# A change to a kernel

A Trainium2 kernel in raw Bass. Each change is traced through the code before it is run; then its result is given, and at the end why.

## The inputs

From the reference program:

~~~python
kernel_name = 'mk_audio_tower_d1_tok_audfeat512_r4_853c15'
~~~

The reference program's inputs, by name, type and shape:

~~~text
x: float32 [8, 64, 1000]
L0_tok_W1: float32 [202, 808]
L0_tok_b1: float32 [808]
L0_tok_W2: float32 [808, 128]
L0_tok_b2: float32 [128]
L0_attn_A: float32 [32, 32]
L0_attn_B: float32 [32, 128]
L0_attn_C: float32 [128, 32]
L0_attn_D: float32 [128]
L0_attn_log_dt: float32 [128]
L0_attn_W_out: float32 [128, 128]
L0_attn_b_out: float32 [128]
L0_ffn_Wuz: float32 [256, 128]
L0_ffn_buz: float32 [256]
L0_ffn_Wwz: float32 [256, 256]
L0_ffn_bwz: float32 [256]
L0_ffn_Wur: float32 [256, 128]
L0_ffn_bur: float32 [256]
L0_ffn_Wwr: float32 [256, 256]
L0_ffn_bwr: float32 [256]
L0_ffn_Wu: float32 [256, 128]
L0_ffn_bu: float32 [256]
L0_ffn_Ww: float32 [256, 256]
L0_ffn_bw: float32 [256]
L0_ffn_Wo: float32 [128, 256]
L0_ffn_bo: float32 [128]
~~~

## The kernel

This version passes the check below. Parts that the changes do not touch are left out, as marked.

~~~python
from contextlib import ExitStack
import concourse.bass as bass
from concourse import mybir
ALU = mybir.AluOpType
ACT = mybir.ActivationFunctionType
F32 = mybir.dt.float32
BF16 = mybir.dt.bfloat16
F16 = mybir.dt.float16
U32 = mybir.dt.uint32
AX = mybir.AxisListType.X
HALF_PI = 1.5707963267948966
TINY = 1e-30
TINY_POWER = 1e-34
EPS = 1e-5
NEWTON = 40
WARM = 14
EARLY = 9
XT_PIECE, SKIP_PIECE = 4, 6
SQRT_PIECE, ATAN_PIECE = 4, 2
# ... lines 20 to 31 stand in the diff
    NB, NC, LEN = x.shape
    KP = dft.shape[0]
    PATCH = 2 * KP
    NS = LEN // PATCH
    NF = PATCH // 2 + 1
    T = NC * NS
    NT = T * NB
    HID = W1.shape[1]
    DM = W2.shape[1]
    N = A.shape[0]
    H = Wwz.shape[0]
    KH = H // 128
    CH = 16
    CT = CH * NB
    NCH = T // CH
    MC = -(-HID // 128)
    ML = HID - 128 * (MC - 1)
    NP = 4
    CP = NC // NP
    PT = CP * NS * NB
    HT = PT // 2
    QS = (-(-PT // CT) + 1) // 2, (PT // CT) // 2
    NG = 2 * NP
    GM = QS[0] * CT
    S0 = -(-NS // 2)
    assert CT == 128 and DM == 128 and KH == 2 and CP * NB == 128 and PT % CT == 0 and HT <= 512 and H == 256
    with ExitStack() as ctx:
        def sb(name, shape, dt=F32):
            return ctx.enter_context(nc.sbuf_tensor(name, shape, dt))
        def sem(name):
            return ctx.enter_context(nc.semaphore(name))
# ... lines 63 to 65 left out
        ident_bf = sb("ident_bf", [128, 128], BF16)
# ... lines 67 to 80 left out
        W2_sb = sb("W2_sb", [128, MC, DM])
# ... lines 82 to 84 left out
        bsum = sb("bsum", [128, 3 * KH])
        gbias = sb("gbias", [128, 3 * KH])
# ... lines 87 to 104 left out
        WDT = sb("WDT", [128, DM])
# ... lines 106 to 126 left out
        states = sb("states", [128, CT])
        wnat = sb("wnat", [128, 3, KH, H])
        wunat = sb("wunat", [128, 3, KH, DM])
        wonat = sb("wonat", [DM, H])
        wT = sb("wT", [128, 3, KH * H])
        wres = sb("wres", [128, 3, KH * H])
        w_first = sb("w_first", [128, 3, KH, H], F16)
        w_rest = sb("w_rest", [128, 2, 3, KH, H], BF16)
        WuT = sb("WuT", [128, 3 * KH, 128])
        WoT = sb("WoT", [128, KH, DM])
        h2 = sb("h2", [128, DM])
        stats2 = sb("stats2", [128, 6])
        mv2 = sb("mv2", [128, 2])
        vare2 = sb("vare2", [128, 1])
# ... lines 141 to 149 stand in the diff
        zgate = sb("zgate", [128, SW])
        coef = sb("coef", [128, SW, 2])
        addend = sb("addend", [128, SW, 2])
        h_hi = sb("h_hi", [128, SW, 2], F16)
        h_lo = sb("h_lo", [128, SW], F16)
        hseq = sb("hseq", [128, CH, SW, 2])
        rh = sb("rh", [128, SW])
        rh_hi = sb("rh_hi", [128, SW], F16)
        rh_lo = sb("rh_lo", [128, SW], F16)
        hchunk = sb("hchunk", [128, KH, CH, NB])
        logit = sb("logit", [128, DM])
        tanh_o = sb("tanh_o", [128, DM])
        sig_o = sb("sig_o", [128, DM])
        res = sb("res", [128, DM])
        ps = ctx.enter_context(nc.psum_tensor("ps", [128, 8, 512], F32))
        def bank(i, p=128, w=512):
            return ps[0:p, i, 0:w]
        def ps_patT(k, g, h):
            return bank(k + (4 if (g, h) == (0, 1) else 0), KP)
        def ps_re(g, h):
            return bank(6 if (g, h) == (0, 1) else 2, NF, HT)
        def ps_im(g, h):
# ... lines 172 to 181 stand in the diff
        tok_in = sem("tok_in")
        rows_in = sem("rows_in")
        dt_in = sem("dt_in")
        a_in = sem("a_in")
        ssm_in = sem("ssm_in")
        gru_in = sem("gru_in")
        consts = sem("consts")
        pool_passed = sem("pool_passed")
        dve_passed = sem("dve_passed")
# ... lines 191 to 221 left out
        gelu_done = sem("gelu_done")
        out_psum = sem("out_psum")
        out_read = sem("out_read")
# ... lines 225 to 239 left out
        s_psum = sem("s_psum")
        s_done = sem("s_done")
        p_psum = sem("p_psum")
        h2_done = sem("h2_done")
        st2_done = sem("st2_done")
        mv2_done = sem("mv2_done")
        h2_stored = sem("h2_stored")
        ve2_done = sem("ve2_done")
        rstd2_done = sem("rstd2_done")
# ... lines 249 to 257 stand in the diff
        r_psum = sem("r_psum")
        z_psum = sem("z_psum")
        c_psum = sem("c_psum")
        r_done = sem("r_done")
        z_done = sem("z_done")
        c_done = sem("c_done")
        rh_hi_done = sem("rh_hi_done")
        rh_full = sem("rh_full")
        rh_lo_done = sem("rh_lo_done")
# ... lines 267 to 279 left out
        def patches(h):
            s0, s1 = (0, S0) if h == 0 else (S0, NS)
            return s0, s1, slice(128 * s0, 128 * s1)
        def group(n):
            return PT * (n // 2) + (n % 2) * GM, QS[n % 2]
        def msize(m):
            return 128 if m < MC - 1 else ML
        def gate_cols(m):
            return slice(m * NB, (m + 1) * NB)
        HALVES = 2 * NEWTON
        def blocked(n, m, slot):
            if slot == 1 and (n % 2 or n >= NG - 2 or m not in (1, 2, 3)):
# ... lines 292 to 299 left out
        for n in range(NG):
            for m in range(MC):
# ... lines 302 to 311 left out
        def newton_bank(i):
            at = [key[0] for key, j in SLOTS.items() if j == i]
            b = 2 if at and (at[0] % 2) else 7
            return bank(b, N, N), bank(b, N, 2 * N)
        OUT_T = out.rearrange("b t d -> t b d")
        def split_weights(eng, ops, g):
            src, rest, done = wT[:, g, :], wres[:, g, :], wp_done[g]
            part = [w.rearrange("p k h -> p (k h)") for w in (w_first[:, g], w_rest[:, 0, g], w_rest[:, 1, g])]
            eng.wait_ge(wT_done, g + 1)
            ops.tensor_scalar(part[0], src, W_CLAMP, -W_CLAMP, ALU.min, ALU.max).then_inc(done, 1)
            eng.wait_ge(done, 1)
            ops.tensor_tensor(rest, src, part[0], ALU.subtract).then_inc(done, 1)
            eng.wait_ge(done, 2)
            ops.tensor_copy(part[1], rest).then_inc(done, 1)
            eng.wait_ge(done, 3)
            ops.tensor_tensor(part[2], rest, part[1], ALU.subtract).then_inc(done, 1)
        def scan(v, dst):
            return v.tensor_tensor_scan(out=dst, data0=coef[:].rearrange("p s i -> p (s i)"),
                                        data1=addend[:].rearrange("p s i -> p (s i)"), initial=0.0,
# ... lines 331 to 333 left out
        def _(sp):
# ... lines 335 to 348 left out
            sp.dma_start(W2_sb[:, 0:MC - 1, :],
                         W2[0:128 * (MC - 1), :].rearrange("(m p) d -> p m d", p=128)).then_inc(tok_in, 16)
            sp.dma_start(W2_sb[0:ML, MC - 1, :], W2[128 * (MC - 1):HID, :]).then_inc(tok_in, 16)
# ... lines 352 to 362 left out
        def _(pool):
# ... lines 364 to 366 left out
            pool.affine_select(out=ident[:], in_=ident[:], compare_op=ALU.not_equal, fill=1.0, base=0,
                               pattern=[[-1, 128]], channel_multiplier=1).then_inc(consts, 1)
            pool.memset(ones_row[:], 1.0).then_inc(consts, 1)
            pool.memset(ones_sq[:], 1.0).then_inc(consts, 1)
            pool.memset(expo_ln[:], -0.5).then_inc(consts, 1)
            for z in (XY[:].rearrange("p a n -> p (a n)"), Dn[:], negMT[:], AbarT[:], states[:]):
                pool.memset(z, 0.0).then_inc(consts, 1)
            pool.memset(coef[:].rearrange("p a n -> p (a n)"), 0.0).then_inc(consts, 1)
            pool.memset(addend[:].rearrange("p a n -> p (a n)"), 0.0).then_inc(consts, 1)
# ... lines 376 to 381 stand in the diff
            pool.tensor_scalar(eye2[:], ident[:, 0:N], 2.0, None, ALU.mult).then_inc(bf_ident, 1)
            pool.dma_start(bias_rows[0:MC - 1, :],
                           b1[0:128 * (MC - 1)].rearrange("(m p) -> m p", p=128)).then_inc(rows_in, 16)
            pool.dma_start(bias_rows[MC - 1:MC, 0:ML],
                           b1[128 * (MC - 1):HID].rearrange("(m p) -> m p", m=1)).then_inc(rows_in, 16)
            for i, v in enumerate((bur, buz, bu, bwr, bwz, bw)):
                r = MC + KH * i
                pool.dma_start(bias_rows[r:r + KH, :],
                               v.rearrange("(m p) -> m p", p=128)).then_inc(rows_in, 16)
# ... lines 391 to 396 left out
            def fold(g):
                for h in range(2):
                    pool.wait_ge(atan_done, 2 * g + h + 1)
                    pool.tensor_tensor(half_of(neghalf[:, g, :], h), half_of(absim[:, g, :], h),
                                       half_of(neghalf[:, g, :], h), ALU.subtract).then_inc(fold_done, 1)
            def tok_head(n):
                nq = group(n)[1]
                pool.wait_ge(mv_done, n + 1)
                pool.tensor_scalar(var_eps[:, 0:nq], mv[:, 0:nq, 1], EPS, None, ALU.add).then_inc(ve_done, 1)
                pool.wait_ge(ve_done, n + 1)
                pool.tensor_tensor(rstd[:, 0:nq], var_eps[:, 0:nq], expo_ln[:, 0:nq], ALU.pow).then_inc(rstd_done, 1)
                if n:
                    pool.wait_ge(y0_read, n)
                pool.wait_ge(out_read, n + 1)
# ... lines 411 to 431 stand in the diff
                pool.tensor_scalar(vare2[:], mv2[:, 1:2], EPS, None, ALU.add).then_inc(ve2_done, 1)
                pool.wait_ge(ve2_done, c + 1)
                pool.tensor_tensor(rstd2[:], vare2[:], expo_ln[:, 0:1], ALU.pow).then_inc(rstd2_done, 1)
                pool.tensor_copy(hres[:, bass.ds(c * DM, DM)], h2[:]).then_inc(h2_stored, 1)
            def copy_states(c, half):
                s0 = half * (CH // 2)
                pool.wait_ge(h_full, CH * c + s0 + CH // 2)
                pool.sem_inc(pool_passed, 1)
                pool.tensor_copy(hchunk[:, :, s0:s0 + CH // 2].rearrange("p k t b -> p t k b"),
                                 hseq[:, s0:s0 + CH // 2, :, 1].rearrange("p t (k b) -> p t k b", k=KH)
                                 ).then_inc(hchunk_done, 1)
            def result(c, first):
                pool.wait_ge(tanho_done, c + 1)
                pool.sem_inc(pool_passed, 1)
                pool.tensor_scalar(sig_o[:], tanh_o[:], 0.5, 0.5, ALU.mult, ALU.add).then_inc(sigo_done, 1)
                if not first:
                    pool.wait_ge(out_dma, 16 * c)
                pool.wait_ge(sigo_done, c + 1)
                pool.sem_inc(pool_passed, 1)
                pool.tensor_tensor(res[:], sig_o[:], hres[:, bass.ds(c * DM, DM)],
                                   ALU.add).then_inc(res_done, 1)
# ... lines 453 to 472 stand in the diff
            for n in range(1, NG):
                g = (n + 1) // 2
                if n % 2 and g < NP:
                    tangent(g)
                if n == NG - 1:
                    post(0)
                tok_head(n - 1)
                if n % 2 and g < NP:
# ... lines 481 to 488 stand in the diff
            for c in range(2, NCH - 1):
                body(c, False, False)
            body(NCH - 1, False, True)
            copy_states(NCH - 1, 1)
            result(NCH - 1, False)
        @block.scalar
        def _(act):
            a = nc.scalar
            act.dma_start(dtrow[:], log_dt.rearrange("(a d) -> a d", a=1)).then_inc(dt_in, 16)
# ... lines 498 to 529 left out
            def newton(i):
                ps_nt, ps_nx = newton_bank(i)
                if i % 2 == 0:
                    act.wait_ge(nt_psum, i // 2 + 1)
                    a.activation(Dn[0:N, :], ps_nt, ACT.Copy).then_inc(dn_done, 1)
                else:
                    act.wait_ge(nx_psum, i // 2 + 1)
                    a.activation(XY[0:N].rearrange("p a n -> p (a n)"), ps_nx, ACT.Copy).then_inc(xy_done, 1)
            for h in range(2):
# ... lines 539 to 545 stand in the diff
            for h in range(2):
                abs_re(0, h)
                square_re(0, h)
                square_im(0, h)
                abs_im(0, h)
            newton(0)
            magnitude(0)
            newton(1)
            load_table(1, ACT.Arctan)
            newton(2)
            act.wait_ge(su_pe, 3)
            a.activation(WoutT[:], bank(5)[:, 0:128], ACT.Copy).then_inc(su_act, 1)
            a.activation(b2_bc[:], bank(2)[:, 0:DM], ACT.Copy)
            a.activation(bout_bc[:], bank(2)[:, DM:2 * DM], ACT.Copy).then_inc(su_act, 1)
            a.activation(bo_bc[:], bank(2)[:, 2 * DM:3 * DM], ACT.Copy).then_inc(su_act, 1)
# ... lines 561 to 566 left out
            a.activation(biasT[:], bank(4)[:, 0:32], ACT.Copy).then_inc(su_act, 1)
            copy_patches(1, 1)
            def ssm_tanh(c, k):
                act.wait_ge(s_psum, CH * c + k + 1)
                k1 = k % (CH // 2)
                a.activation(states[0:N, k * NB:(k + 1) * NB], ps_s[k // (CH // 2)][:, k1 * NB:(k1 + 1) * NB],
                             ACT.Tanh).then_inc(s_done, 1)
            def copy_weights(i):
                act.wait_ge(su_pe, 4 + i)
                if i < 3:
                    a.activation(wT[:, i, :], bank(WEIGHT_BANKS[i]), ACT.Copy,
                                 scale=W_SCALE * (0.5 if i == 2 else 1.0)).then_inc(wT_done, 1)
                elif i == 3:
                    a.activation(WuT[:, 0:4, :].rearrange("p a d -> p (a d)"), bank(WEIGHT_BANKS[3]), ACT.Copy,
                                 scale=G_SCALE).then_inc(wT_done, 1)
                else:
                    b = WEIGHT_BANKS[4]
                    a.activation(WuT[:, 4:6, :].rearrange("p a d -> p (a d)"), ps[:, b, 0:256], ACT.Copy,
                                 scale=G_SCALE)
                    a.activation(WoT[:].rearrange("p a d -> p (a d)"), ps[:, b, 256:512], ACT.Copy,
                                 scale=1.0 / H_SCALE).then_inc(wT_done, 1)
            def copy_xT(n):
                t0, nq = group(n)
                act.wait_ge(xT_psum, n + 1)
                a.activation(xlnT[:, t0:t0 + nq * CT], ps_row[:, 0:nq * CT], ACT.Copy).then_inc(xT_copied, 1)
# ... lines 592 to 605 stand in the diff
                if (n, m, slot) in SCANS:
                    k = SCANS[n, m, slot]
                    ssm_tanh(k // CH, k % CH)
            for n in range(NG):
                nt = group(n)[1] * CT
                g = n // 2 + 1
                for m in range(MC):
                    p = MC * n + m
                    k = msize(m)
                    serial(n, m, 0)
                    act.wait_ge(hid_psum, p + 1)
                    a.activation(hid[0:k, p % 2, 0:nt], ps_hid[p % 2][0:k, 0:nt], ACT.Gelu,
# ... lines 618 to 626 stand in the diff
                        copy_xT(n - 1)
                    if n % 2 == 0 and g < NP:
                        if m == 1:
                            abs_re(g, 0)
                        if m == 2:
                            square_re(g, 0)
                            square_im(g, 0)
                            abs_im(g, 0)
                        if m == 3:
# ... lines 636 to 640 left out
                        if m == SQRT_PIECE:
                            magnitude(g)
                    if n % 2 == 1 and g < NP and m == ATAN_PIECE:
                        arctangent(g)
                    if n % 2 == 1 and g + 1 < NP and m in (4, 6):
                        copy_patches(g + 1, m // 2 - 2)
                    if (n, m) in WEIGHTS_AT:
                        copy_weights(WEIGHTS_AT[n, m])
                    if (n, m + 1) == SCAN_FROM:
# ... lines 650 to 674 stand in the diff
            body(0, False, True, True, True)
            for c in range(1, NCH - 3):
                body(c, True, True, True, True)
            body(NCH - 3, True, True, True, False)
            body(NCH - 2, True, True, False, False)
            body(NCH - 1, True, False, False, False)
            act.wait_ge(logit_done, NCH)
            a.activation(tanh_o[:], logit[:], ACT.Tanh, scale=0.5).then_inc(tanho_done, 1)
        @block.vector
        def _(dve):
# ... lines 685 to 716 left out
            def angle(g):
                dve.wait_ge(sign_done, g + 1)
                for h in range(2):
                    dve.wait_ge(fold_done, 2 * g + h + 1)
                    last = v.scalar_tensor_tensor(
# ... lines 722 to 724 left out
                last.then_inc(ang_done, 1)
            for h in range(2):
                copy_patches(0, h)
            dve.wait_ge(su_act, 1)
            v.tensor_scalar(dtrow[:], dtrow[:], 1e-4, 1.0, ALU.max, ALU.min).then_inc(su_dve, 1)
            dve.wait_ge(su_dve, 1)
            v.reduce_sum(dtsum[:], dtrow[:], AX).then_inc(su_dve, 1)
            dve.wait_ge(a_in, 16)
            v.transpose(AT[:], A_sb[:]).then_inc(su_dve, 1)
            read_spectra(0, 0)
            dve.wait_ge(su_act, 2)
# ... lines 736 to 742 stand in the diff
            dve.wait_ge(su_dve, 6)
            v.tensor_tensor(sq[:], Mt[:, 0, :], Mt[:, 0, :], ALU.mult).then_inc(su_dve, 1)
            v.tensor_scalar(negMT[0:N, :], Mt[:, 0, :], -1.0, None, ALU.mult).then_inc(su_dve, 1)
            dve.wait_ge(su_dve, 8)
            v.reduce_sum(sqsum[:], sq[:], AX).then_inc(su_dve, 1)
            add_power(0, 0)
            dve.wait_ge(sq_psum, 1)
            v.reciprocal(scale0[:], bank(5)[0:N, 0:1]).then_inc(su_dve, 1)
            dve.wait_ge(su_dve, 10)
# ... lines 752 to 767 left out
            v.tensor_tensor(bsum[:], biasT[:, MC:MC + 3 * KH], biasT[:, MC + 3 * KH:MC + 6 * KH],
                            ALU.add).then_inc(su_dve, 1)
            dve.wait_ge(su_dve, 14)
            v.tensor_scalar(gbias[:], bsum[:], G_SCALE, None, ALU.mult).then_inc(su_dve, 1)
# ... lines 772 to 777 left out
            def add_rows(n):
# ... lines 779 to 783 left out
                for q in range(nq):
                    last = v.tensor_tensor(h1[:, q, :], ps_out[:, q * DM:(q + 1) * DM], b2_bc[:], ALU.add)
                last.then_inc(out_read, 1)
            def moments(n):
                nq = group(n)[1]
                dve.wait_ge(out_read, n + 1)
                for q in range(nq):
                    last = v.bn_stats(stats[:, q, :], h1[:, q, :])
                last.then_inc(st_done, 1)
                dve.wait_ge(st_done, n + 1)
                for q in range(nq):
                    last = v.bn_aggr(mv[:, q, :], stats[:, q, :])
                last.then_inc(mv_done, 1)
            def norm(n):
                dve.wait_ge(rstd_done, n + 1)
                for q in range(group(n)[1]):
                    last = v.tensor_scalar(xln[:, q, :], h1[:, q, :], mv[:, q, 0:1], rstd[:, q:q + 1],
                                           ALU.subtract, ALU.mult)
                last.then_inc(xln_done, 1)
            def post_h2(c, first):
                dve.wait_ge(p_psum, c + 1)
                if not first:
                    dve.wait_ge(h2_stored, c)
                v.tensor_tensor(h2[:], ps_p, hres[:, bass.ds(c * DM, DM)], ALU.add).then_inc(h2_done, 1)
# ... lines 808 to 810 left out
            def post_aggr(c):
                dve.wait_ge(st2_done, c + 1)
                dve.sem_inc(dve_passed, 1)
                v.bn_aggr(mv2[:], stats2[:]).then_inc(mv2_done, 1)
            def post_norm(c):
                dve.wait_ge(rstd2_done, c + 1)
                v.tensor_scalar(x2[:], h2[:], mv2[:, 0:1], rstd2[:, 0:1], ALU.subtract,
                                ALU.mult).then_inc(x2_done, 1)
            def discretize():
                dve.wait_ge(xy_done, NEWTON)
                v.scalar_tensor_tensor(out=AbarT[0:N, :], in0=XY[0:N, 1, :], scalar=2.0, in1=eye[0:N, :],
                                       op0=ALU.mult, op1=ALU.subtract).then_inc(bar_done, 1)
                dve.wait_ge(b_psum, 1)
                v.tensor_scalar(BbarT[:], bank(0)[:, 0:N], dtcol[:, 0:1], None, ALU.mult).then_inc(bar_done, 1)
            for n in range(NG):
                g = n // 2 + 1
                if n == NG - 1:
# ... lines 828 to 849 left out
                if n == NG - 2:
# ... lines 851 to 854 left out
                if n == NG - 2:
# ... lines 856 to 860 left out
            add_rows(NG - 1)
            def body(c, first, last):
                for j in range(CH):
                    t = CH * c + j
                    h_prev = hseq[:, (j - 1) % CH, :, 1]
                    dve.wait_ge(r_done, t + 1)
                    v.scalar_tensor_tensor(out=rh_hi[:], in0=tanh_r[:], scalar=1.0, in1=h_prev,
                                           op0=ALU.add, op1=ALU.mult).then_inc(rh_hi_done, 1)
                    v.scalar_tensor_tensor(out=rh[:], in0=tanh_r[:], scalar=1.0, in1=h_prev,
                                           op0=ALU.add, op1=ALU.mult).then_inc(rh_full, 1)
                    dve.wait_ge(rh_full, t + 1)
                    v.tensor_tensor(rh_lo[:], rh[:], rh_hi[:], ALU.subtract).then_inc(rh_lo_done, 1)
                    dve.wait_ge(z_done, t + 1)
                    v.tensor_scalar(zgate[:], tanh_z[:], 0.5, 0.5, ALU.mult, ALU.add).then_inc(zg_done, 1)
                    v.tensor_scalar(coef[:, :, 1], tanh_z[:], -0.5 * H_SCALE, 0.5 * H_SCALE, ALU.mult,
# ... lines 876 to 883 stand in the diff
                    if not first and j == CH // 2:
                        dve.wait_ge(hchunk_done, 2 * c)
                    scan(v, hseq[:, j].rearrange("p s i -> p (s i)")).then_inc(h_full, 1)
                    dve.wait_ge(h_full, t + 1)
                    v.tensor_tensor(h_lo[:], hseq[:, j, :, 1], h_hi[:, :, 1],
                                    ALU.subtract).then_inc(h_lo_done, 1)
                    if first and j == 0:
                        moments(NG - 1)
                    if first and j == LAST_ROWS_AT - 1:
                        norm(NG - 1)
                    if first and j == LAST_ROWS_AT + 3:
                        residual(NG - 1)
                    if not last and j == 0:
                        post_h2(c + 1, False)
                    if not last and j == 1:
                        post_stats(c + 1)
                    if not last and j == 2:
                        post_aggr(c + 1)
                    if not last and j == NORM_AT:
                        post_norm(c + 1)
                    if not first and j == LOGIT_AT:
# ... lines 905 to 913 left out
        def _(pe):
            mm, tr = nc.tensor.matmul, nc.tensor.transpose
            def transposes(g, h):
                s0, s1, cols = patches(h)
# ... lines 918 to 922 left out
                for k in range(2):
                    for sg in range(s0, s1):
                        n0 = sg * PATCH + k * KP
                        last = tr(ps_patT(k, g, h)[:, (sg - s0) * 128:(sg - s0 + 1) * 128],
                                  x_sb[:, g, n0:n0 + KP], ident[:])
                last.then_inc(patT_psum, 1)
            def spectra(g, h):
# ... lines 930 to 937 left out
                for part, dst in ((0, ps_re(g, h)), (1, ps_im(g, h))):
                    for k in range(2):
                        v = patT[:, k, :].rearrange("p (s b c) -> p c s b", s=NS, b=NB)
                        last = mm(dst, dft_sb[:, k, part, :], v[:, h * (CP // 2):(h + 1) * (CP // 2)],
                                  start=k == 0, stop=k == 1)
                last.then_inc(spec_psum, 1)
            def wait_newton(i):
                pe.wait_ge(xy_done if i % 2 else dn_done, i // 2 + 1)
            def newton(i):
# ... lines 947 to 949 left out
                if i % 2 == 0:
                    mm(ps_nt, eye2[:], eye[:], start=True, stop=False)
                    mm(ps_nt, negMT[:], XY[:, 0, :], start=False, stop=True).then_inc(nt_psum, 1)
                else:
                    mm(ps_nx[:, 0:N], XY[:, 1, :], Dn[:], start=True, stop=True)
                    mm(ps_nx[:, N:2 * N], Dn[:], XY[:, 1, :], start=True, stop=True).then_inc(nx_psum, 1)
            pe.wait_ge(consts, 1)
            for _ in range(WARM):
                tr(bank(6)[:, 0:128], ident[:], ident[:])
            for h in range(2):
# ... lines 960 to 966 stand in the diff
            mm(bank(5)[0:N, 0:1], ones_sq[:], sqsum[:], start=True, stop=True).then_inc(sq_psum, 1)
            transposes(1, 0)
            pe.wait_ge(ssm_in, 16 * 7)
            pe.wait_ge(re_read, 1)
            mm(bank(2)[:, 0:3 * DM], ones_row[:], vec_rows[:].rearrange("p a d -> p (a d)"),
               start=True, stop=True).then_inc(su_pe, 1)
            pe.wait_ge(su_dve, 11)
            tr(bank(5)[:, 0:128], Wout_sb[:], ident[:]).then_inc(su_pe, 1)
            pe.wait_ge(im_read, 2)
# ... lines 976 to 978 left out
            tr(bank(4)[:, 0:32], bias_rows[:], ident[0:32, 0:32]).then_inc(bias_psum, 1)
            transposes(1, 1)
            pe.wait_ge(su_act, 6)
            def ssm_input(c, half):
                mm(ps_s[half], BbarT[:], xlnT[:, bass.ds(c * CT + half * (CT // 2), CT // 2)], start=True,
                   stop=False, skip_group_check=True)
            def ssm_step(c, k, first=False):
                if not first:
                    pe.wait_ge(s_done, CH * c + k)
                k0, k1 = (k - 1) % CH, k % (CH // 2)
                mm(ps_s[k // (CH // 2)][:, k1 * NB:(k1 + 1) * NB], AbarT[:], states[:, k0 * NB:(k0 + 1) * NB],
                   start=False, stop=(k1 == CH // 2 - 1), skip_group_check=True).then_inc(s_psum, 1)
# ... lines 991 to 1009 stand in the diff
                    pe.wait_ge(gru_in, 16 * 7)
                    pe.wait_ge(su_dve, 15)
                    pe.wait_ge(re_read, 2 * NP)
                    pe.wait_ge(im_read, 2 * NP)
                if i >= 2:
                    pe.wait_ge(wT_done, i - 1)
                if i < 3:
                    for k in range(KH):
                        for m in range(KH):
                            last = tr(bank(b)[:, k * H + m * 128:k * H + (m + 1) * 128],
                                      wnat[:, i, m, k * 128:(k + 1) * 128], ident[:])
                elif i == 3:
                    for u in range(4):
                        last = tr(bank(b)[:, u * 128:(u + 1) * 128], wunat[:, u // 2, u % 2, :], ident[:])
                else:
                    for u in range(4, 6):
                        tr(bank(b)[:, (u - 4) * 128:(u - 3) * 128], wunat[:, u // 2, u % 2, :], ident[:])
                    for k in range(KH):
                        last = tr(bank(b)[:, 256 + k * 128:384 + k * 128], wonat[:, k * 128:(k + 1) * 128],
                                  ident[:])
                last.then_inc(su_pe, 1)
# ... lines 1031 to 1051 left out
            def up(n, m, half):
                t0, nq = group(n)
                p = MC * n + m
                k = msize(m)
                feats = (magT, angT)[half]
                last = mm(ps_hid[p % 2][0:k, 0:nq * CT], W1_sb[:, half, m * 128:m * 128 + k],
                          feats[:, t0:t0 + nq * CT], start=half == 0, stop=half == 1)
                if half == 1:
                    last.then_inc(hid_psum, 1)
            def down(n, m):
                nq = group(n)[1]
                p = MC * n + m
                k = msize(m)
                if m == 0 and n:
                    pe.wait_ge(out_read, n)
                pe.wait_ge(gelu_done, p + 1)
                for q in range(nq):
                    last = mm(ps_out[:, q * DM:(q + 1) * DM], hid[0:k, p % 2, q * 128:(q + 1) * 128],
                              W2_sb[0:k, m, :], start=(m == 0 and q == 0), stop=(m == MC - 1),
                              skip_group_check=True)
                if m == MC - 1:
                    last.then_inc(out_psum, 1)
            def transpose_x(n):
# ... lines 1075 to 1077 left out
                for q in range(group(n)[1]):
                    last = tr(ps_row[:, q * 128:(q + 1) * 128], xln[:, q, :], ident[:])
                last.then_inc(xT_psum, 1)
            def skip(n):
                t0, nq = group(n)
                pe.wait_ge(xT_copied, n + 1)
                for q in range(nq):
                    last = mm(ps_row[:, q * DM:(q + 1) * DM], xlnT[:, t0 + q * CT:t0 + (q + 1) * CT], WDT[:],
                              start=(q == 0), stop=(q == nq - 1), skip_group_check=True)
                last.then_inc(y0_psum, 1)
            pe.wait_ge(su_dve, 13)
            for n in range(NG):
                g = n // 2 + 1
                shared = n % 2 == 0 and n < NG - 2 and n > 0
                if n % 2 == 0:
                    pe.wait_ge(ang_done, n // 2 + 1)
                for m in range(MC):
# ... lines 1095 to 1100 left out
                        if m == 0 and n:
                            wait_newton(SLOTS[n, 0, 0] - 1)
                        spectra(g, m // 2)
                    if n and m == XT_PIECE:
                        if shared:
                            wait_newton(SLOTS[n, m, 0])
                        transpose_x(n - 1)
                    if n and m == SKIP_PIECE:
                        if shared:
                            wait_newton(SLOTS[n, m - 1, 2])
# ... lines 1111 to 1119 stand in the diff
                        transpose_weights(WEIGHTS_AT[(n, m + 1) if m < MC - 1 else (n + 1, 0)])
                    serial(n, m, 1)
                    if m:
                        down(n, m - 1)
                    elif n:
                        down(n - 1, MC - 1)
                    serial(n, m, 2)
                    if (n, m + 1) == SCAN_FROM:
                        pe.wait_ge(xy_done, NEWTON)
# ... lines 1129 to 1151 stand in the diff
                if k == 0:
                    pe.wait_ge(hchunk_done, 2 * c + 2)
                last = mm(ps_o, hchunk[:, k].rearrange("p t b -> p (t b)"), WoT[:, k, :],
                          start=k == 0, stop=k == KH - 1)
                if k == KH - 1:
                    last.then_inc(o_psum, 1)
            ssm_out(1, False)
            ssm_input(2, 0)
            ssm_input(2, 1)
# ... lines 1161 to 1199 stand in the diff
                        transpose_x(NG - 1)
                    if not out_before and j == LAST_ROWS_AT + 2:
                        skip(NG - 1)
                    if out_before and j in (OUT_AT, OUT_AT + 1):
                        output_product(c - 1, j - OUT_AT)
# ... lines 1205 to 1211 stand in the diff
                        ssm_out(c + 2, False)
            body(0, False, True, True, True)
            for c in range(1, NCH - 3):
                body(c, True, True, True, True)
            body(NCH - 3, True, True, True, False)
            body(NCH - 2, True, True, False, False)
            body(NCH - 1, True, False, False, False)
            output_product(NCH - 1, 0)
            output_product(NCH - 1, 1)
# ... lines 1221 to 1233 left out
    both = np.stack([cos, sin], axis=1).reshape(2, _PATCH // 2, 2, _PATCH // 2 + 1)
# ... lines 1235 to 1253 left out
~~~

## The check

Each version is built for the chip and then run in the instruction-level simulator with its race detector on. The run must end, and the outputs must be finite and agree with the reference within bounds. A version can fail by a data race, a semaphore race, a deadlock, NaN or inf, wrong values, a read of memory that it has not written, or a refusal by the build. The simulator fills memory that was never written with NaN and refuses most reads of bytes that still belong to an earlier tile.

## Change 1, to the kernel above

~~~diff
--- before.py
+++ after.py
@@ -20,12 +20,12 @@
 SCAN_FROM = 5, 4
 WEIGHTS_AT = {(5, 4): 0, (5, 5): 1, (5, 6): 2, (6, 0): 3, (6, 1): 4}
 WEIGHT_BANKS = (1, 2, 1, 2, 1)
-FIRST_GATES = {1: (0,), 2: (1,), 3: (2,), 4: (3,), 5: (4, 5)}
 W_SCALE = 2.0 ** 8
 H_SCALE = 2.0 ** 14
 G_SCALE = W_SCALE * H_SCALE
 W_CLAMP = 60000.0
 OUT_AT, NORM_AT, TRANSPOSE_AT, LOGIT_AT, GATES_AT = 2, 4, 5, 6, 7
+SEED_AT = 1
 LAST_ROWS_AT = 2
 def audio_tower(nc, x, W1, b1, W2, b2, A, Bm, C, D, log_dt, W_out, b_out,
                 Wuz, buz, Wwz, bwz, Wur, bur, Wwr, bwr, Wu, bu, Ww, bw, Wo, bo, dft, out):
@@ -141,9 +141,7 @@
         rstd2 = sb("rstd2", [128, 1])
         x2 = sb("x2", [128, DM])
         x2T = sb("x2T", [128, CT])
-        gin = sb("gin", [128, CH, 3, KH * NB])
-        gparts = sb("gparts", [128, 3, CH, 3, KH * NB], BF16)
-        gres = sb("gres", [128, CH // 2, KH * NB])
+        zeros = sb("zeros", [128, CT])
         SW = KH * NB
         tanh_r = sb("tanh_r", [128, SW])
         tanh_z = sb("tanh_z", [128, SW])
@@ -172,10 +170,9 @@
             return bank(7 if (g, h) == (0, 1) else 3, NF, HT)
         ps_hid = [bank(4), bank(5)]
         ps_out, ps_row = bank(6), bank(7)
-        ps_gate = [bank(4 + g, 128, SW) for g in range(3)]
+        ps_gate = [ps[:, 4 + g, :].rearrange("p (q m t b) -> p q m t b", q=2, m=KH, t=CH) for g in range(3)]
         ps_s = [bank(0, N, CT // 2), bank(3, N, CT // 2)]
         ps_p = bank(2, 128, CT)
-        ps_x = [bank(1, 128, CT), ps_p]
         ps_o = bank(7, 128, DM)
         x_in = [sem(f"x_in{g}") for g in range(NP)]
         dft_in = sem("dft_in")
@@ -249,9 +246,8 @@
         x2_done = sem("x2_done")
         x2T_psum = sem("x2T_psum")
         x2T_done = sem("x2T_done")
-        gx_psum = sem("gx_psum")
-        gin_done = sem("gin_done")
-        gp_chain = sem("gp_chain")
+        bits_set = sem("bits_set")
+        seed_done = sem("seed_done")
         h_hi_done = sem("h_hi_done")
         h_full = sem("h_full")
         h_lo_done = sem("h_lo_done")
@@ -376,6 +372,7 @@
             pool.memset(hseq[:].rearrange("p a b n -> p (a b n)"), 0.0).then_inc(consts, 1)
             pool.memset(h_hi[:].rearrange("p a n -> p (a n)"), 0.0).then_inc(consts, 1)
             pool.memset(h_lo[:], 0.0).then_inc(consts, 1)
+            pool.memset(zeros[:], 0.0).then_inc(consts, 1)
             pool.wait_ge(consts, 1)
             pool.tensor_copy(ident_bf[:], ident[:]).then_inc(bf_ident, 1)
             pool.tensor_copy(eye[:], ident[:, 0:N]).then_inc(bf_ident, 1)
@@ -411,21 +408,6 @@
                 for q in range(nq):
                     last = pool.tensor_tensor(h1b[:, q, :], h1[:, q, :], bout_bc[:], ALU.add)
                 last.then_inc(h1b_done, 1)
-            def split(c, half, g):
-                s0 = half * (CH // 2)
-                base = 24 * c + 12 * half + 4 * g
-                src = gin[:, s0:s0 + CH // 2, g, :]
-                part = [gparts[:, i, s0:s0 + CH // 2, g, :] for i in range(3)]
-                pool.wait_ge(gin_done, 6 * c + 2 * g + 2)
-                pool.sem_inc(pool_passed, 1)
-                pool.tensor_copy(part[0], src).then_inc(gp_chain, 1)
-                pool.wait_ge(gp_chain, base + 1)
-                pool.tensor_tensor(gres[:], src, part[0], ALU.subtract).then_inc(gp_chain, 1)
-                pool.wait_ge(gp_chain, base + 2)
-                pool.sem_inc(pool_passed, 1)
-                pool.tensor_copy(part[1], gres[:]).then_inc(gp_chain, 1)
-                pool.wait_ge(gp_chain, base + 3)
-                pool.tensor_tensor(part[2], gres[:], part[1], ALU.subtract).then_inc(gp_chain, 1)
             def post(c):
                 pool.wait_ge(mv2_done, c + 1)
                 pool.sem_inc(pool_passed, 1)
@@ -453,20 +435,12 @@
             def body(c, first, last, first_store=False):
                 if not first:
                     copy_states(c - 1, 1)
-                    pool.wait_ge(c_psum, CH * c)
-                split(c, 1, 0)
-                split(c, 1, 1)
                 if not last:
                     post(c + 1)
-                split(c, 1, 2)
                 if not first:
                     result(c - 1, first_store)
                     pool.wait_ge(o_psum, c)
                 copy_states(c, 0)
-                if not last:
-                    pool.wait_ge(c_psum, CH * c + CH // 2)
-                    for g in range(3):
-                        split(c + 1, 0, g)
             tangent(0)
             fold(0)
             pool.wait_ge(su_act, 5)
@@ -481,8 +455,6 @@
                     fold(g)
                 if n == NG - 3:
                     split_weights(pool, pool, 0)
-            for g in range(3):
-                split(0, 0, g)
             tok_head(NG - 1)
             body(0, True, False)
             body(1, False, False, True)
@@ -539,7 +511,7 @@
                 copy_patches(0, h)
             act.wait_ge(dt_in, 16)
             a.activation(dtrow[:], dtrow[:], ACT.Exp).then_inc(su_act, 1)
-            act.wait_ge(consts, 14)
+            act.wait_ge(consts, 15)
             load_table(0, ACT.Sqrt)
             act.wait_ge(su_pe, 1)
             a.activation(dtcol[:], bank(5)[:, 0:1], ACT.Copy, scale=1.0 / DM).then_inc(su_act, 1)
@@ -592,14 +564,10 @@
             def copy_x2T(c):
                 act.wait_ge(x2T_psum, c + 1)
                 a.activation(x2T[:], ps_p, ACT.Copy).then_inc(x2T_done, 1)
-            def copy_gin(c, i, first):
+            def seed_gate(c, i):
                 g, m = i // KH, i % KH
-                act.wait_ge(gx_psum, 3 * KH * c + i + 1)
-                if not first and i == 0:
-                    act.wait_ge(gp_chain, 24 * c)
-                a.activation(gin[:, :, g, gate_cols(m)],
-                             ps_x[i % 2].rearrange("p (t b) -> p t b", b=NB),
-                             ACT.Identity, bias=gbias[:, i:i + 1]).then_inc(gin_done, 1)
+                a.activation(ps_gate[g][:, c % 2, m].rearrange("p t b -> p (t b)"), zeros[:],
+                             ACT.Identity, bias=gbias[:, i:i + 1]).then_inc(seed_done, 1)
             def serial(n, m, slot):
                 if (n, m, slot) in SLOTS:
                     newton(SLOTS[n, m, slot])
@@ -618,9 +586,6 @@
                                  bias=biasT[0:k, m:m + 1]).then_inc(gelu_done, 1)
                     if n == NG - 1 and m == 0:
                         copy_x2T(0)
-                    if n == NG - 1 and m - 1 in FIRST_GATES:
-                        for i in FIRST_GATES[m - 1]:
-                            copy_gin(0, i, True)
                     serial(n, m, 1)
                     serial(n, m, 2)
                     if n and m == XT_PIECE:
@@ -650,25 +615,34 @@
                         act.wait_ge(c_w_psum, 1)
                         a.activation(WCT[:], bank(3)[0:N, 0:DM], ACT.Copy).then_inc(wct_done, 1)
             ssm_tanh(2, 0)
+            for i in range(3 * KH):
+                act.wait_ge(bits_set, i // KH + 1)
+                seed_gate(0, i)
+            def gate(c, j, g):
+                return ps_gate[g][:, c % 2, :, j, :]
+            def halves(tile):
+                return tile.rearrange("p (m b) -> p m b", m=KH)
             def body(c, out_before, post_next, scan_2, scan_3):
                 for j in range(CH):
                     t = CH * c + j
                     act.wait_ge(r_psum, t + 1)
-                    a.activation(tanh_r[:], ps_gate[0], ACT.Tanh, scale=0.5 / G_SCALE).then_inc(r_done, 1)
+                    a.activation(halves(tanh_r[:]), gate(c, j, 0), ACT.Tanh, scale=0.5 / G_SCALE).then_inc(r_done, 1)
                     act.wait_ge(z_psum, t + 1)
-                    a.activation(tanh_z[:], ps_gate[1], ACT.Tanh, scale=0.5 / G_SCALE).then_inc(z_done, 1)
+                    a.activation(halves(tanh_z[:]), gate(c, j, 1), ACT.Tanh, scale=0.5 / G_SCALE).then_inc(z_done, 1)
                     if scan_2 and j < CH - 1:
                         ssm_tanh(c + 2, j + 1)
                     if scan_3 and j == CH - 1:
                         ssm_tanh(c + 3, 0)
+                    if post_next and 0 <= j - SEED_AT < 2 * KH:
+                        seed_gate(c + 1, j - SEED_AT)
                     act.wait_ge(c_psum, t + 1)
-                    a.activation(addend[:, :, 0], ps_gate[2], ACT.Tanh, scale=1.0 / G_SCALE).then_inc(c_done, 1)
+                    a.activation(halves(addend[:, :, 0]), gate(c, j, 2), ACT.Tanh, scale=1.0 / G_SCALE).then_inc(c_done, 1)
+                    if post_next and 2 * KH <= j - SEED_AT < 3 * KH:
+                        seed_gate(c + 1, j - SEED_AT)
                     if not out_before and j == LAST_ROWS_AT + 1:
                         copy_xT(NG - 1)
                     if post_next and j == TRANSPOSE_AT + 1:
                         copy_x2T(c + 1)
-                    if post_next and 0 <= j - GATES_AT - 1 < 3 * KH:
-                        copy_gin(c + 1, j - GATES_AT - 1, False)
                     if out_before and j == LOGIT_AT + 1:
                         act.wait_ge(logit_done, c)
                         a.activation(tanh_o[:], logit[:], ACT.Tanh, scale=0.5).then_inc(tanho_done, 1)
@@ -736,7 +710,7 @@
             v.tensor_scalar(negdt[:], dtcol[:], -0.5, None, ALU.mult).then_inc(su_dve, 1)
             dve.wait_ge(su_dve, 4)
             dve.wait_ge(bf_ident, 3)
-            dve.wait_ge(consts, 14)
+            dve.wait_ge(consts, 15)
             for i, src in enumerate((AT, A_sb)):
                 v.scalar_tensor_tensor(out=Mt[:, i, :], in0=src[:], scalar=negdt[0:N, :], in1=eye[0:N, :],
                                        op0=ALU.mult, op1=ALU.add).then_inc(su_dve, 1)
@@ -876,8 +850,8 @@
                                     ALU.add).then_inc(zh_done, 1)
                     dve.wait_ge(zg_done, t + 1)
                     v.tensor_tensor(addend[:, :, 1], zgate[:], h_prev, ALU.mult).then_inc(zh_done, 1)
+                    dve.wait_ge(c_done, t + 1)
                     dve.wait_ge(zh_done, 2 * t + 2)
-                    dve.wait_ge(c_done, t + 1)
                     scan(v, h_hi[:].rearrange("p s i -> p (s i)")).then_inc(h_hi_done, 1)
                     if not first and j == 0:
                         dve.wait_ge(hchunk_done, 2 * c - 1)
@@ -960,7 +934,7 @@
                 transposes(0, h)
             spectra(0, 0)
             pe.wait_ge(su_dve, 2)
-            pe.wait_ge(consts, 14)
+            pe.wait_ge(consts, 15)
             mm(bank(5)[:, 0:1], ones_row[:], dtsum[:], start=True, stop=True).then_inc(su_pe, 1)
             spectra(0, 1)
             pe.wait_ge(su_dve, 9)
@@ -991,19 +965,18 @@
             def ssm_out(c, first):
                 pe.wait_ge(s_done, CH * (c + 1))
                 if not first:
-                    pe.wait_ge(gin_done, 3 * KH * c)
+                    pe.wait_ge(x2T_done, c)
                 mm(ps_p, states[0:N, :], WCT[:], start=True, stop=True).then_inc(p_psum, 1)
             def transpose_x2(c):
                 pe.wait_ge(x2_done, c + 1)
                 tr(ps_p, x2[:], ident[:]).then_inc(x2T_psum, 1)
-            def gate_inputs(c, i, first):
+            def gate_inputs(c, i):
+                g, m = i // KH, i % KH
                 if i == 0:
                     pe.wait_ge(x2T_done, c + 1)
-                    if not first:
-                        pe.wait_ge(gin_done, 3 * KH * c)
-                if i >= 2:
-                    pe.wait_ge(gin_done, 3 * KH * c + i - 1)
-                mm(ps_x[i % 2], WuT[:, i, :], x2T[:], start=True, stop=True).then_inc(gx_psum, 1)
+                pe.wait_ge(seed_done, 3 * KH * c + i + 1)
+                mm(ps_gate[g][:, c % 2, m].rearrange("p t b -> p (t b)"), WuT[:, i, :], x2T[:], start=False,
+                   stop=True, skip_group_check=True)
             def transpose_weights(i):
                 b = WEIGHT_BANKS[i]
                 if i == 0:
@@ -1111,9 +1084,6 @@
                         skip(n - 1)
                     if n == NG - 1 and m == 0:
                         transpose_x2(0)
-                    if n == NG - 1 and m in FIRST_GATES:
-                        for i in FIRST_GATES[m]:
-                            gate_inputs(0, i, True)
                     if n % 2 == 1 and g + 1 < NP and m in (3, 5):
                         transposes(g + 1, (m - 3) // 2)
                     if (n, m + 1) in WEIGHTS_AT or (m == MC - 1 and (n + 1, 0) in WEIGHTS_AT):
@@ -1129,23 +1099,19 @@
                         mm(bank(0)[:, 0:N], B_sb[:], XY[0:N, 1, :], start=True, stop=True).then_inc(b_psum, 1)
                         mm(bank(3)[0:N, 0:DM], C_sb[:], WoutT[:], start=True, stop=True).then_inc(c_w_psum, 1)
             down(NG - 1, MC - 1)
-            def place_inputs(c, j, g):
-                if j % (CH // 2) == 0:
-                    pe.wait_ge(gp_chain, 24 * c + 12 * (j // (CH // 2)) + 4 * g + 4)
-                for i in range(3):
-                    mm(ps_gate[g], ident_bf[:], gparts[:, i, j, g, :], start=(i == 0), stop=False,
-                       skip_group_check=True)
-            def recur_hi(g, state):
+            def gate(c, j, g, m):
+                return ps_gate[g][:, c % 2, m, j, :]
+            def recur_hi(c, j, g, state):
                 for m in range(KH):
                     for k in range(KH):
                         for w in (w_first[:, g, k], w_rest[:, 0, g, k], w_rest[:, 1, g, k]):
-                            mm(ps_gate[g][:, gate_cols(m)], w[:, m * 128:(m + 1) * 128],
+                            mm(gate(c, j, g, m), w[:, m * 128:(m + 1) * 128],
                                state[:, k * NB:(k + 1) * NB], start=False, stop=False, skip_group_check=True)
-            def recur_lo(g, state):
+            def recur_lo(c, j, g, state):
                 for m in range(KH):
                     for k in range(KH):
-                        last = mm(ps_gate[g][:, gate_cols(m)], w_first[:, g, k, m * 128:(m + 1) * 128],
-                                  state[:, k * NB:(k + 1) * NB], start=False, stop=(m, k) == (KH - 1, KH - 1),
+                        last = mm(gate(c, j, g, m), w_first[:, g, k, m * 128:(m + 1) * 128],
+                                  state[:, k * NB:(k + 1) * NB], start=False, stop=k == KH - 1,
                                   skip_group_check=True)
                 return last
             def output_product(c, k):
@@ -1161,39 +1127,33 @@
             ssm_step(2, 0)
             for g in range(3):
                 pe.wait_ge(wp_done[g], 4)
-            place_inputs(0, 0, 0)
-            place_inputs(0, 0, 1)
+            pe.wait_ge(gelu_done, MC * NG)
+            pe.wait_ge(out_read, NG)
+            for g in range(3):
+                mm(bank(4 + g), ident_bf[:], w_first[:, g].rearrange("p k h -> p (k h)"), start=True,
+                   stop=True).then_inc(bits_set, 1)
+            for i in range(3 * KH):
+                gate_inputs(0, i)
             def body(c, out_before, post_next, scan_2, scan_3):
                 for j in range(CH):
                     t = CH * c + j
                     start_of_all = not out_before and j == 0
                     if not start_of_all:
                         pe.wait_ge(h_hi_done, t)
-                    recur_hi(0, h_hi[:, :, 1])
+                    recur_hi(c, j, 0, h_hi[:, :, 1])
                     if not start_of_all:
                         pe.wait_ge(h_lo_done, t)
-                    recur_lo(0, h_lo[:]).then_inc(r_psum, 1)
-                    if start_of_all:
-                        pe.wait_ge(out_read, NG)
-                    else:
-                        pe.wait_ge(c_done, t)
-                    place_inputs(c, j, 2)
-                    recur_hi(1, h_hi[:, :, 1])
-                    recur_lo(1, h_lo[:]).then_inc(z_psum, 1)
+                    recur_lo(c, j, 0, h_lo[:]).then_inc(r_psum, 1)
+                    recur_hi(c, j, 1, h_hi[:, :, 1])
+                    recur_lo(c, j, 1, h_lo[:]).then_inc(z_psum, 1)
                     if scan_2 and j < CH - 1:
                         ssm_step(c + 2, j + 1)
                     if scan_3 and j == CH - 1:
                         ssm_step(c + 3, 0)
                     pe.wait_ge(rh_hi_done, t + 1)
-                    recur_hi(2, rh_hi[:])
+                    recur_hi(c, j, 2, rh_hi[:])
                     pe.wait_ge(rh_lo_done, t + 1)
-                    recur_lo(2, rh_lo[:]).then_inc(c_psum, 1)
-                    if post_next or j < CH - 1:
-                        pe.wait_ge(r_done, t + 1)
-                        pe.wait_ge(z_done, t + 1)
-                        nxt = (c, j + 1) if j < CH - 1 else (c + 1, 0)
-                        place_inputs(*nxt, 0)
-                        place_inputs(*nxt, 1)
+                    recur_lo(c, j, 2, rh_lo[:]).then_inc(c_psum, 1)
                     if scan_2 and out_before and j == 1:
                         ssm_input(c + 2, 1)
                     if not out_before and j == LAST_ROWS_AT:
@@ -1205,7 +1165,12 @@
                     if post_next and j == TRANSPOSE_AT:
                         transpose_x2(c + 1)
                     if post_next and 0 <= j - GATES_AT < 3 * KH:
-                        gate_inputs(c + 1, j - GATES_AT, False)
+                        i = j - GATES_AT
+                        if i // KH == 1:
+                            pe.wait_ge(z_done, t + 1)
+                        if i // KH == 2:
+                            pe.wait_ge(c_done, t + 1)
+                        gate_inputs(c + 1, i)
                     if scan_3 and j == CH - 3:
                         ssm_input(c + 3, 0)
                     if scan_2 and j == CH - 2:
~~~

### Trace

1. Hunks in order.
 - Constants: `FIRST_GATES` goes, `SEED_AT = 1` comes.
 - SBUF: `gin`, `gparts`, `gres` go; `zeros` [128, CT] F32 comes.
 - PSUM: `ps_gate[g]` becomes all of bank 4+g viewed as (q, m, t, b); `ps_x` goes.
 - Semaphores: `gx_psum`, `gin_done`, `gp_chain` go; `bits_set`, `seed_done` come.
 - Pool: one more memset on `consts`; `split` and its `c_psum` waits go.
 - ACT: `consts` wait 14 to 15 (also DVE and PE); `copy_gin` becomes `seed_gate`; the tanh operands become 3-D; seeds are placed in the prologue and at j = 1..6.
 - DVE: the waits on `c_done` and `zh_done` swap.
 - PE: `ssm_out` waits `x2T_done`; `gate_inputs` accumulates into `ps_gate`; `place_inputs` goes; three full-bank matmuls and six `gate_inputs(0, i)` come before the body.

2. Shapes. `CT == 128` and `CH = 16` give NB = 8, and KH = 2. The view is 2·2·16·8 = 512 fp32, one whole bank. `ps_gate[g][:, c % 2, m]` is 128 contiguous columns and `gate(c, j, g, m)` is 8 columns. `halves(tanh_r[:])` is [128, 2, 8], matching `ps_gate[g][:, c % 2, :, j, :]`. `addend[:, :, 0]` is 16 strided elements split 2×8, a regular pattern. ACT writes PSUM in fp32, a legal 4-byte dtype. SBUF use shrinks.

3. Are the accumulate bits right? `mm(bank(4 + g), ident_bf[:], w_first[:, g]..., start=True, stop=True)` covers 512 columns and 128 partitions. No later matmul in banks 4..6 has start=True. The Trainium skill's PSUM page says ACT writes neither set nor clear the bits, and that a matmul without `first_mm` accumulates where the bit is set. So a seed written afterwards is kept and added to. The initial data is overwritten by the seed for each parity before use. `w_first` is clamped to ±60000 and `wp_done[g]` 4 is awaited, so it is written. BF16 stationary with F16 moving already occurs in `recur_hi`, where `w_rest` is BF16 and the state is F16. Values close.

4. Are banks 4..6 free before the bit-setting matmuls? `pe.wait_ge(gelu_done, MC * NG)` covers ACT's last read of banks 4 and 5; `pe.wait_ge(out_read, NG)` covers DVE's last read of bank 6. The later `transpose_x(NG - 1)` and `skip` use bank 7. Closed.

5. `consts`: one more increment and the visible waits for 14 go to 15. ACT, PE and DVE wait 15; `zeros` is thus written before ACT reads it. `gbias` comes at `su_dve` 15, which PE awaits in `transpose_weights(0)`; ACT reaches the seeds only after PE increments that follow it. Closed.

6. `ssm_out(c)` rewrites `ps_p`, bank 2. The last reader is `copy_x2T(c - 1)`, giving `x2T_done` = c, which is the new wait. `copy_x2T(c + 1)` rewrites `x2T` after `x2T_psum`, which PE raises in program order after all of `gate_inputs(c, ...)`; the skill says matmuls complete in program order. Closed.

7. Steady state, seeds against PE in one bank. For chunk c, j = 1: ACT does tanh_r, tanh_z, then `seed_gate(c + 1, 0)` into bank 4. PE has passed `r_psum` t+1 and its next bank 4 write waits `h_hi_done`, behind `c_done` t+1, which ACT raises after the seed. The same chain covers bank 5 at j = 3, 4. At j = 5, 6 the seeds of bank 6 follow the candidate tanh; PE's next bank 6 write waits `rh_hi_done`, behind the next `r_done`, which ACT raises later. Closed.

8. Steady state, `gate_inputs` against ACT reads. j = 7..12 gives i = 0..5, after all seeds of that chunk at j = 1..6.
 - i = 0, 1: bank 4; tanh_r of t finished, since `rh_hi_done` t+1 follows `r_done` t+1.
 - i = 2, 3: `pe.wait_ge(z_done, t + 1)`.
 - i = 4, 5: `pe.wait_ge(c_done, t + 1)`.
 ACT next reads each bank only after the next `r_psum`, `z_psum` or `c_psum`, raised after these matmuls. These waits protect different columns of one bank, so they are about the bank. Closed. The last chunk has post_next False, so neither side runs: seeds total 6·NCH, and the waits 6c+i+1 match.

9. Prologue, where seeds and `gate_inputs` run together. ACT runs
 `act.wait_ge(bits_set, i // KH + 1)` then `seed_gate(0, i)` for i = 0..5.
 PE runs three bit-setting matmuls, then `gate_inputs(0, i)` with `pe.wait_ge(seed_done, 3 * KH * c + i + 1)`.
 Pairing by bank: i = 0 and 1 are bank 4, m = 0 and m = 1; i = 2, 3 are bank 5; i = 4, 5 are bank 6.
 Question: what holds ACT's seed 1 away from PE's `gate_inputs(0, 0)`? PE needs `seed_done` ≥ 1 and `x2T_done` ≥ 1; the second was raised during n = NG - 1. ACT's seed 1 needs `bits_set` ≥ 1, already met for seed 0. Nothing on either side names the other: seed 1 may be writing bank 4 columns 128..255 while the matmul writes bank 4 columns 0..127, all 128 partitions on both.

10. Is that harmless because the columns are disjoint? The Trainium skill's PSUM page says a TensorE write and a ScalarE write to one bank and quadrant collide even at disjoint columns, and that the colliding ScalarE write is mostly dropped. So it is a conflict.

11. Does timing separate them? ACT may start seed 0 when the first bit matmul ends; PE still has two 512-column matmuls, roughly 216 ns each when warm. One ScalarE instruction of 128 elements costs around 300 ns. Seed 0 then ends before PE is through, and seed 1 is in flight about when `gate_inputs(0, 0)` may go. For i = 2 PE waits `seed_done` ≥ 3, raised just as seed 3 begins in bank 5, and likewise `seed_done` ≥ 5 against seed 5 in bank 6. If PE keeps up with ACT, these pairs start nearly together. No semaphore orders any of the three pairs.

12. Remaining places. Pool's removed `c_psum` waits belonged to the gate splitting; `copy_states` keeps `h_full` and `o_psum`, `post` keeps `mv2_done`, `result` keeps `tanho_done`. The `pool_passed` increments lost with `split` have no waiter in the printed lines; left-out lines could hold one. The DVE swap awaits the same two semaphores. No cycle: PE's prologue needs ACT's seeds, which need only `bits_set`, and `ssm_step(2, 0)` comes earlier on PE for `ssm_tanh(2, 0)`.

13. Weighing: layout, bits, counts and the steady loop close. The prologue leaves three unordered pairs of an ACT write and a PE write in one PSUM bank, met before the first recurrent step. Forecast: the check reports a data race of the PSUM bank kind, at `gate_inputs(0, i)` for even i against `seed_gate(0, i + 1)`. The remaining doubt is whether the detector objects to disjoint columns.

Verdict before the run: it fails with a data race (chance of passing: 16 in 100).

### Result

The version failed with a data race.

~~~text
PsumBankConflict: PSUM bank conflict (core 0): PE WRITE(ps) and the earlier Activation WRITE(ps) both use PSUM bank 4, partitions 0-31, and nothing orders them: the earlier instruction is Activation instruction #254 and engine PE is only synchronized with Activation instructions through #253.
Prior Instruction I-1162 : ACT Activation wait:S[bits_set]>=1 out=[dt.float32@ps_set+2176:[[4096, 128], [1, 128]]] in=[dt.float32@zeros_set:[[128, 128], [1, 128]], dt.float32@gbias_set+1:[[6, 128], [1, 1]], 1, 0] func=ActivationFunctionType.Identity  update:S[seed_done]++1
Current Instruction I-10475 :  PE Matmult wait:S[seed_done]>=1 out=[dt.float32@ps_set+2048:[[4096, 128], [1, 128]]] in=[dt.float32@x2T_set:[[128, 128], [1, 128]], dt.float32@WuT_set:[[768, 128], [1, 128]]] start_tensor_calc=False stop_tensor_calc=True tile_size=(128, 128) tile_position=(0, 0) 
~~~

## Trying a fix

Step 9 of the trace found this fault. Activation #254, the write at `ps_set+2176` that updates `seed_done`, is `seed_gate(0, 1)`; the PE write at `ps_set+2048` with `seed_done` >= 1 is `gate_inputs(0, 0)`, ordered only through #253. PE must await both seeds of each bank.

~~~diff
--- before.py
+++ after.py
@@ -975,5 +975,5 @@
                 if i == 0:
                     pe.wait_ge(x2T_done, c + 1)
-                pe.wait_ge(seed_done, 3 * KH * c + i + 1)
+                pe.wait_ge(seed_done, 3 * KH * c + KH * (g + 1))
                 mm(ps_gate[g][:, c % 2, m].rearrange("p t b -> p (t b)"), WuT[:, i, :], x2T[:], start=False,
                    stop=True, skip_group_check=True)
~~~

The prologue waits become 2, 2, 4, 4, 6, 6, so both ACT writes to a bank precede either PE write, in banks 4, 5 and 6. ACT's seeds need only `bits_set`, so no cycle arises. In the loop all six seeds stand at j = 1..6, before the products at j = 7..12, and the counts are reachable. The remaining risk is a hidden fault where the removed `gp_chain` or `gin_done` waits ordered something in left-out lines, or in the numerical result. Chance of passing: 86 in 100.

The patched version passed the check.

The run confirms that awaiting both seeds of a bank leaves no race that the check reports; the patched version was not run on a chip. The patch cures the fault and keeps the change whole. It gives up only the overlap of one half's product with the other half's seed in the same bank; seeds of later banks may still run beside it.

## Why change 1 failed

The rule is the one that step 10 takes from the Trainium skill's PSUM page: accesses by two engines are kept apart by bank and quadrant, not by address.

Before the change only PE wrote the gate banks: ACT put its bias into `gin` in SBUF, and PE's input products went to `ps_x` in banks 1 and 2.

On a chip, an overlap would do harm: the skill measured this collision at disjoint columns too, on one host, with the ScalarE write mostly dropped, so most of the bias seed could be lost.

The trace in hindsight. The forecast was right, and by the real cause: step 9 named the pair that the check reported, and step 10 gave the bank rule.

One number in step 11 is imprecise: with the [128,1] bias `gbias[:, i:i + 1]`, the skill's formula gives (128 + 335)/1.2, about 386 ns for one instruction; 300 ns is nearer to the spacing of back-to-back ones, which overlap by about 93 ns. The conclusion survives, since two 512-column matmuls take about 431 ns. This timing is an estimate, not a measurement of this kernel.

The result settles step 13's doubt: the detector objects to disjoint columns. Step 12's remark on `pool_passed` rested on left-out lines; the patched version shows the lost increments harmless for this check. No second fault showed.

To carry over. When two engines come to use different columns of one PSUM bank, check that every access of the one is ordered before or after every access of the other in the same bank and quadrant, and not only where the columns are the same; examine a back-to-back prologue separately from the spaced-out loop.
